# Selective-scan block with residual, followed by a top-two mixture-of-experts layer

A Trainium2 kernel in raw Bass, and a series of changes to it. Each change is traced through the code, then its result is given.

The first phase walks `B` = 4 batches. PE projects the inputs, ACT and Vector apply the convolution and SiLU, Pool normalises rows with `normalise`, and `exps`, `soft`, `logs`, `gap` and `total` form a softplus per channel tile `q` in `p_e`, `p_dt` and the PSUM banks `DTP`. The second phase runs `DT` * `NS` = 64 scan steps per batch: ACT writes decays into `HS`, Vector scans, Vector and Pool multiply by C, and PE sums into `Y`, while the previous batch's rows pass through normalisation, router and shared expert. The last phase handles `UNITS` = 47 blocks of 128 routed rows, gathered and scattered by Pool, with expert weights loaded by SP and cut by Vector's `split` into a high and a low part. Each engine runs its own instruction stream, and semaphore counts, some of them in lines left out, order one stream against another.

## The inputs

The reference program's inputs, by name, type and shape:

~~~text
x: float32 [4, 512, 512]
ctx_1024: float32 [4, 512, 256]
L0_xattn_in_proj_w: float32 [512, 256]
L0_xattn_conv_w: float32 [512, 1, 4]
L0_xattn_conv_b: float32 [512]
L0_xattn_x_proj_w: float32 [48, 512]
L0_xattn_dt_proj_w: float32 [512, 16]
L0_xattn_dt_proj_b: float32 [512]
L0_xattn_A_log: float32 [512, 16]
L0_xattn_D: float32 [512]
L0_ffn_gate_w: float32 [16, 512]
L0_ffn_w_gate_up: float32 [16, 512, 704]
L0_ffn_w_down: float32 [16, 352, 512]
L0_ffn_shared_gate_up: float32 [512, 1408]
L0_ffn_shared_down: float32 [704, 512]
~~~

## The kernel

This version passes the check below. Parts that the changes do not touch are left out, as marked.

~~~python
import concourse.bass as bass
from concourse import mybir
from contextlib import ExitStack
F32 = mybir.dt.float32
I32 = mybir.dt.int32
U32 = mybir.dt.uint32
F32R = mybir.dt.float32r
ALU = mybir.AluOpType
ACT = mybir.ActivationFunctionType
AX = mybir.AxisListType
P = 128
B, L = 4, 512
DM, H = 256, 512
DT, NE = H // P, 16
NS, RK = 16, 16
NX = RK + 1 + 2 * NS
I = 352
IT = [(0, 128), (128, 128), (256, 96)]
KH = H // P
T = B * L
NT = T // P
TB = L // P
K = 2
UNITS = T * K // P + NE - 1
SPARE = 2 * P
EPS = 1e-5
GRP = 4
NG = NS // GRP
STEPS = DT * NS
RING_H, RING_G, RING_P = 3, 6, 2
POOL_N = (1, 5, 9, 13)
DVE_N = tuple(n for n in range(NS) if n not in POOL_N)
ORDER = (0, 2, 3, 1, 4, 6, 7, 5, 8, 10, 11, 9, 12, 14, 15, 13)
NV, NP = len(DVE_N), len(POOL_N)
SKIP_AT, DU_AT = 8, 2
EXPS_AT, SOFT_AT, LOGS_AT, GAP_AT, CLEAR_AT = (3, 4, 5, 6), (5, 6, 7, 8), 8, (10, 11, 12, 13), 10
RSTD_AFTER = 1
BEYOND = 2240
SWISH_AFTER = 1
SPLIT = 10
PE_AT = (1, 1, 2, 4, 4, 4, 4, 5, 5, 5, 6, 8, 8, 8, 8, 9, 10)
LATE_AT = (0, 0, 0, 0, 1, 2, 3, 4, 5, 6, 6, 6, 6, 6, 6, 6, 6)
XN_TURN_AT = (12, 9)
GATE_AT, HT_AT, XN_AT, XNT_AT = 9, 4, (14, 10), (15, 15)
TAKE_AT, LOGITS_AT, GATED_AT, HIDDEN_AT, STATS_AT, ADD_AT = 2, 5, 4, (12, 15), (8, 1), 15
# ... lines 46 to 49 left out
def by_vector(n):
    return sum(m < n for m in DVE_N)
def by_pool(n):
    return sum(m < n for m in POOL_N)
def program(nc, x, ctxT, inT, convw, convb, xpT, dtT, dtb, alog, dskip, gateT, wgu, wdn, sgu, sdn, out):
    bc_d = nc.dram_tensor("bc_scratch", [B, 2 * NS, L], F32, kind="Internal").ap()
    u_d = nc.dram_tensor("u_scratch", [B, P, DT, L], F32, kind="Internal").ap()
    dt_d = nc.dram_tensor("dt_scratch", [B, P, DT, L], F32, kind="Internal").ap()
    sz_d = nc.dram_tensor("silu_z_scratch", [B, P, DT, L], F32, kind="Internal").ap()
    x1_d = nc.dram_tensor("x1_scratch", [T, H], F32, kind="Internal").ap()
    xn_d = nc.dram_tensor("xn_scratch", [T + SPARE, H], F32, kind="Internal").ap()
    def batch_rows(t, b):
        return t[bass.ds(b * L, L), :].rearrange("(t p) h -> p t h", p=P)
    with ExitStack() as stack:
        def sb(name, shape, dt=F32):
            return stack.enter_context(nc.sbuf_tensor(name, shape, dt))
        def sem(name):
            return stack.enter_context(nc.semaphore(name))
        bank = [stack.enter_context(nc.psum_tensor(f"bank{i}", [P, 512], F32)) for i in range(8)]
        XIN, XDB, DTP = bank[0:2], bank[2], bank[4:8]
        SZT = ((bank[3], bank[3], bank[2], bank[3]), (bank[3], bank[2], bank[3], bank[2]))
        HS, Y, GU, YO, TP = bank[0:3], bank[3], bank[4:6], bank[6], bank[7]
        G, U = GU
        LG = YO[:, 0:NE]
        RANK, TOT, TABLE = bank[0], bank[3], bank[7]
        TX, TH, ROUNDED = bank[3], bank[7], bank[0:3]
# ... lines 76 to 92 left out
        def psb(name, shape, dt=F32):
            return pre.enter_context(nc.sbuf_tensor(name, shape, dt))
# ... lines 95 to 116 left out
        dbu = scan.enter_context(nc.sbuf_tensor("dbu", [P, NS, L], F32))
        gs = scan.enter_context(nc.sbuf_tensor("gs", [P, RING_G, L], F32))
# ... lines 119 to 141 left out
        def msb(name, shape, dt=F32):
            return slots.enter_context(nc.sbuf_tensor(name, shape, dt))
# ... lines 144 to 153 left out
        e_gu1 = raw.enter_context(nc.sbuf_tensor("e_gu1", [P, KH, 2 * I], F32))
# ... lines 155 to 192 left out
        bcs = both.enter_context(nc.sbuf_tensor("bcs", [P, 2, NS, L], F32))
# ... lines 194 to 250 left out
        def held(eng):
            eng.sem_inc(waits_passed)
        def from_one(eng, count):
            eng.sem_inc(count, 1)
        def wait(eng, sem_, count):
            if count > 0:
                eng.wait_ge(sem_, count)
        @block.sync
        def _(sp):
            for count in (out_stored, xn0_stored, xn1_stored):
                from_one(sp, count)
            def load_ctx(b):
                wait(sp, xin_ready, (b - 1) * DT)
                sp.dma_start(p_ctx[b % 2][:], ctxT[b:b + 1].rearrange("a (t p) l -> p (a t) l", p=P)).then_inc(ctx_loaded, 16)
            def load_x(b):
                wait(sp, z_turned, (b - 1) * TB)
                sp.dma_start(p_x[b % 2][:], batch_rows(x, b)).then_inc(z_loaded[b % 2], 16)
            def dt_store(b):
                sp.wait_ge(dt_ready, b * DT + DT)
                sp.dma_start(dt_d[b:b + 1].rearrange("a p t l -> p (a t) l"), p_dt[:]).then_inc(dt_stored, 16)
            def sz_store(b):
                sp.wait_ge(sz_ready, b * TB + TB)
                sp.dma_start(sz_d[b:b + 1].rearrange("a p t l -> p (a t) l"), p_sz[:]).then_inc(sz_stored, 16)
# ... lines 274 to 279 left out
            def load_bc(b, g, which):
                dst, row, done = ((Bs, 0, b_loaded), (Cs, NS, c_loaded))[which]
                src = bc_d[bass.ds(b, 1), row + g * GRP:row + (g + 1) * GRP, :].rearrange("a n l -> a (n l)")
                sp.dma_start(dst[:, g * GRP:(g + 1) * GRP, :].rearrange("p n l -> p (n l)"),
                             src.to_broadcast([P, GRP * L])).then_inc(done[g], 16)
            def load_dtu(b, q):
                par = q % 2
# ... lines 287 to 349 left out
            def xt_load(j, jb):
                sp.wait_ge(x1_stored, jb * 16 * DT + 16 * DT)
                sp.dma_start(xt[:, j[1], :], x1_d[bass.ds(j[0] * P, P), :]).then_inc(xt_loaded[j[1]], 16)
# ... lines 353 to 355 left out
            def out_store(f):
                sp.wait_ge(down_added, 1 + f[0] + 1)
                sp.dma_start(out[bass.ds(f[0] * P, P), :], xt[:, (f[1] + 2) % 4, :]).then_inc(out_stored, 16)
            def slot(b, q, rows, last=False):
                i = b * DT + q
                later = not (isinstance(b, int) and b == 0 and q == 0)
                more = later and not (last and q == DT - 1)
                nb, nq = (b, q + 1) if q < DT - 1 else (b + 1, 0)
                new_bc = q == DT - 1 and not last
                j = ((b - 1) * DT + q, q)
                if more:
                    sp.wait_ge(exp_done, i * NS)
                    sp.wait_ge(w_ready, i)
                    sp.wait_ge(du_ready, i)
                    held(sp)
                    load_dtu(nb, nq)
                if new_bc:
                    for g in range(NG):
                        sp.wait_ge(dbu_ready, i * NG + g + 1)
                        load_bc(b + 1, g, 0)
                if later:
                    x1_store(*((b, q - 1) if q else (b - 1, DT - 1)), i - 1)
                if more:
                    sp.wait_ge(x1_stored, i * 16)
                    held(sp)
                    load_xsz(nb, nq)
                if rows:
                    sp.wait_ge(out_stored, 1 + j[0] * 16)
                    held(sp)
                    if q == 0:
                        xt_load(j, b - 1)
                    if q < TB - 1:
                        xt_load((j[0] + 1, q + 1), b - 1)
                if new_bc:
                    for g in range(NG):
                        sp.wait_ge(g_ready, i * NV + by_vector(g * GRP + GRP))
                        sp.wait_ge(gp_ready, i * NP + by_pool(g * GRP + GRP))
                        load_bc(b + 1, g, 1)
                        if rows and g == 2:
                            out_store(j)
                            xn_store(j)
                elif rows:
                    out_store(j)
                    xn_store(j)
# ... lines 400 to 409 left out
            with sp.Fori(1, B - 1) as b:
                for q in range(DT):
                    slot(b, q, True)
            for q in range(DT):
                slot(B - 1, q, True, last=True)
            def load_gu(e, ring):
                sp.dma_start(e_gu[ring][:], wgu[bass.ds(e, 1)].rearrange("a (t p) n -> p (a t) n", p=P)).then_inc(gu_loaded[ring], 16)
            def load_dn(e):
                sp.dma_start(e_dn[:, 0:2, :], wdn[bass.ds(e, 1), 0:2 * P, :].rearrange("a (t p) n -> p (a t) n", p=P)).then_inc(dn_loaded, 16)
                sp.dma_start(e_dn[0:IT[2][1], 2, :], wdn[bass.ds(e, 1), 2 * P:I, :].rearrange("a p n -> (a p) n")).then_inc(dn_loaded, 16)
            x1_store(B - 1, DT - 1, B * DT - 1)
            first = NT - TB
            sp.wait_ge(out_stored, 1 + first * 16)
            for q in range(2):
                xt_load((first + q, q), B - 1)
            out_store((first, 0))
            sp.wait_ge(out_stored, 1 + (first + 1) * 16)
            xt_load((first + 2, 2), B - 1)
            xn_store((first, 0))
            out_store((first + 1, 1))
            sp.wait_ge(out_stored, 1 + (first + 2) * 16)
            xt_load((NT - 1, TB - 1), B - 1)
            sp.wait_ge(ymm_done, B * STEPS)
            load_gu(0, 0)
            load_dn(0)
            for q in range(1, TB):
                xn_store((first + q, q))
            for f in range(first + 2, NT + 1):
                out_store((f, f % TB))
            def next_expert(e, ring):
                if not (isinstance(e, int) and e == 1):
                    sp.wait_ge(gu_split, e - 1)
                    held(sp)
                load_gu(e, ring)
                sp.wait_ge(dn_split, e)
                held(sp)
                load_dn(e)
            sp.wait_ge(tables_ready, 1)
            next_expert(1, 1)
# ... lines 449 to 456 left out
        def _(pe):
# ... lines 458 to 461 left out
            def x_in(b, q):
                if q == 0:
                    pe.wait_ge(ctx_loaded, b * 16 + 16)
                wait(pe, conv_done, b * DT + q - 1)
                for t in range(2):
                    last = mm(XIN[q % 2][:], p_in[:, t, q * P:(q + 1) * P], p_ctx[b % 2][:, t, :], start=t == 0, stop=t == 1)
                last.then_inc(xin_ready, 1)
            def z_turn(b, q):
                pe.wait_ge(z_norm, b * TB + q + 1)
                final = b == B - 1
                if q == 0:
                    wait(pe, sz_ready, b * TB)
                elif q == (1 if final else 2):
                    pe.wait_ge(xd_copied, b + (not final))
                else:
                    pe.wait_ge(sz_ready, b * TB + ((0, 1, 0, 2), (0, 0, 1, 2))[final][q])
# ... lines 478 to 480 left out
            def x_dbl(b):
                wait(pe, sz_ready, b * TB + TB * (b == B - 1))
                for q in range(DT):
                    pe.wait_ge(u_ready, b * DT + q + 1)
                    last = mm(XDB[0:NX, :], p_xp[:, q, :], p_u[:, q, :], start=q == 0, stop=q == DT - 1)
                last.then_inc(xd_ready, 1)
            def dt_in(b, q):
                pe.wait_ge(xd_copied, b + 1)
                wait(pe, dt_ready, (b - 1) * DT + q + 1)
                mm(DTP[q][:], p_dtw[:, q * P:(q + 1) * P], p_xd[0:RK + 1, :], start=True, stop=True).then_inc(dtp_ready, 1)
            for q in range(DT):
                x_in(0, q)
# ... lines 493 to 521 left out
            def y_sum(b, q, m):
# ... lines 523 to 531 left out
                else:
                    pe.wait_ge(g_ready, i * NV + by_vector(n) + 1)
                    tile = gs[:, (q * NV + by_vector(n)) % RING_G, :]
                add_turned(tile, m == 0, m == NS - 1).then_inc(ymm_done, 1)
            def xn_turn(j, x1_count):
                pe.wait_ge(xn_ready, j[0] + 1)
# ... lines 538 to 549 left out
            def shared(f, routed, residual=False):
                at = (f[1] + 2) % 4
                lhs = [f_xnT[:, at, t * P:(t + 1) * P] for t in range(KH)]
                def rows_in(c, half):
                    dst, off, done = GU[c], half * 2 * I + c * I, (gate_ready, up_ready)[half]
                    def piece(ts):
# ... lines 556 to 564 left out
                        if ts[-1] == KH - 1:
                            last.then_inc(done, 1)
                    return [lambda: piece([0, 1]), lambda: piece([2, 3])]
                def turn(c):
# ... lines 569 to 587 left out
            def slot(b, q, rows):
                i = b * DT + q
                late, early = [], []
                if rows:
                    f = ((b - 1) * DT + q, q)
                    late = shared(f, f[0] + 1, residual=True)[SPLIT:]
                    early = shared((f[0] + 1, (q + 1) % TB), f[0] + 1)[:SPLIT]
                elif q == DT - 1:
                    early = shared((0, 0), 0)[:SPLIT]
                if rows:
                    router(f, f[0], f[0])
                for piece in early[0:PE_AT[0]] + late[0:LATE_AT[0]]:
                    piece()
                for n in range(NS):
                    y_sum(b, q, n)
                    for piece in early[PE_AT[n]:PE_AT[n + 1]] + late[LATE_AT[n]:LATE_AT[n + 1]]:
                        piece()
                    if rows and n == XN_TURN_AT[q > 0]:
                        xn_turn(f, i)
            for q in range(DT):
                if q == DT - 1:
                    pe.wait_ge(weights_loaded, 16 * 7)
                    pe.wait_ge(dummy_ready, 1)
                    pe.wait_ge(dt_ready, B * DT)
                slot(0, q, False)
            with pe.Fori(1, B) as b:
                for q in range(DT):
                    slot(b, q, True)
            def whole(f, routed):
                for piece in shared(f, routed):
                    piece()
# ... lines 619 to 650 left out
            def in_parts(dst, lhs, rhs, first, final):
# ... lines 652 to 654 left out
                return mm(dst, a_lo, w_hi, start=False, stop=final)
            def up(k, par, half, e, ring):
                if half == 0:
                    pe.wait_ge(xT_split, k + 1)
                pe.wait_ge((gate_split, gu_split)[half], e + 1)
                dst, done, free = ((G, eg_ready, esg_ready), (U, eu_ready, eu_taken))[half]
                pe.wait_ge(free, k)
                for t in range(KH):
                    w = [a[:, bass.ds(ring, 1), t, half * I:(half + 1) * I].rearrange("p a n -> p (a n)") for a in (e_gu_hi, e_gu_lo)]
                    rows = [a[:, par, t * P:(t + 1) * P] for a in (e_xT_hi, e_xT_lo)]
                    last = in_parts(dst[:, 0:I], rows, w, t == 0, t == KH - 1)
                last.then_inc(done, 1)
            def h_turn(k):
                pe.wait_ge(eh_ready, k + 1)
# ... lines 669 to 671 left out
                last.then_inc(ehT_ready, 1)
            def down(k, e, ring):
                pe.wait_ge(hT_split, k + 1)
                pe.wait_ge(dn_split, e + 1)
                pe.wait_ge(ey_taken, 1 + k)
                for t in range(3):
                    n = IT[t][1]
                    w = [a[0:n, bass.ds(ring, 1), t, :].rearrange("p a n -> p (a n)") for a in (e_dn_hi, e_dn_lo)]
                    last = in_parts(YO[:], [a[0:n, t, :] for a in (e_hT_hi, e_hT_lo)], w, t == 0, t == 2)
                last.then_inc(ey_ready, 1)
            rest = shared((NT + 1, 1), NT + 1)
            for piece in rest[:SPLIT - 2]:
# ... lines 684 to 714 left out
        def _(act):
# ... lines 716 to 719 left out
            def conv_first(b, q):
                act.wait_ge(xin_ready, b * DT + q + 1)
                f(p_acc[:, q, :], XIN[q % 2][:], ACT.Identity, scale=c_conv[:, q, 3:4], bias=c_convb[:, q:q + 1]).then_inc(acc_ready, 1)
            def conv_again(b, q):
                act.wait_ge(u_ready, (b - 1) * DT + q + 1)
                conv_first(b, q)
            def silu_u(b):
                wait(act, u_stored, b * 16)
                for q in range(DT):
                    act.wait_ge(conv_done, b * DT + q + 1)
                    f(p_u[:, q, :], p_acc[:, q, :], ACT.Silu).then_inc(u_ready, 1)
            def silu_z(b, q):
                if q == 0:
                    wait(act, sz_stored, b * 16)
                act.wait_ge(z_turned, b * TB + q + 1)
                f(p_sz[:, q, :], SZT[b == B - 1][q][:], ACT.Silu).then_inc(sz_ready, 1)
            def xd_copy(b):
                act.wait_ge(xd_ready, b + 1)
                wait(act, bc_stored, b * 16)
                f(p_xd[:], XDB[0:NX, :], ACT.Identity, bias=ident[0:NX, RK:RK + 1]).then_inc(xd_copied, 1)
            def exps(b, q):
                act.wait_ge(dtp_ready, b * DT + q + 1)
                wait(act, gap_ready, (b - 1) * DT + q + 1)
                f(p_e[:, q, :], DTP[q][:], ACT.Abs).then_inc(abs_done, 1)
                act.wait_ge(abs_done, b * DT + q + 1)
                f(p_e[:, q, :], p_e[:, q, :], ACT.Exp, scale=-1.0).then_inc(e_ready, 1)
            def logs(b):
                for q in range(DT):
                    act.wait_ge(wm_ready, b * DT + q + 1)
                    f(p_e[:, q, :], DTP[q][:], ACT.Ln, bias=1.0).then_inc(ln_ready, 1)
            for q in range(DT):
                conv_first(0, q)
            for b in range(B - 1):
                silu_u(b)
                conv_again(b + 1, 0)
                conv_again(b + 1, 1)
                silu_z(b, 0)
                xd_copy(b)
                silu_z(b, 1)
                conv_again(b + 1, 2)
                silu_z(b, 2)
                silu_z(b, 3)
                if b == 0:
                    act.wait_ge(const_loaded, 16 * 7)
                    f(c_a[:], c_alog[:], ACT.Exp).then_inc(a_exp, 1)
# ... lines 765 to 773 left out
            def decay(b, q, n):
                k = q * NS + n
                if not (isinstance(b, int) and b == 0 and k < RING_H):
                    m = last_in_bank(k)
                    if m % NS in POOL_N:
                        act.wait_ge(scan_done, b * STEPS + m + 1)
                    else:
                        act.wait_ge(g_ready, (b * DT + m // NS) * NV + by_vector(m % NS) + 1)
# ... lines 782 to 786 left out
            def skip(b, q):
                i = b * DT + q
                act.wait_ge(u_loaded[q % 2], b * 32 + (q // 2) * 16 + 16)
                if not (isinstance(i, int) and i == 0):
                    act.wait_ge(ymm_done, (i - 1) * NS + SKIP_AT + 1)
                f(m_du[:], m_u[:, q % 2, :], ACT.Identity, scale=c_d[:, q:q + 1], bias=zero[:]).then_inc(du_ready, 1)
            def gate(fx, c):
                act.wait_ge(gate_ready, 2 * fx[0] + c + 1)
                act.wait_ge(h_ready, 1 + 2 * fx[0])
                f(f_sg[:, c, :], GU[c][:, 0:I], ACT.Tanh, scale=0.5)
                f(f_g[:, c, :], GU[c][:, 0:I], ACT.Copy, scale=0.5).then_inc(sg_ready, 1)
                act.wait_ge(sg_ready, 2 * fx[0] + c + 1)
                f(f_sg[:, c, :], f_sg[:, c, :], ACT.Identity, bias=1.0).then_inc(raised, 1)
            def hT_copy(fx, c):
                act.wait_ge(hT_ready, 1 + 2 * fx[0] + c + 1)
# ... lines 802 to 804 left out
            def xn(j, stored):
                act.wait_ge(norm_ready, j[0] + 1)
                act.wait_ge(xn_stored[j[1] % 2], 1 + stored)
                act.wait_ge(xnT_ready, 1 + j[0] - (isinstance(j[0], int) and j[0] > 0))
                f(f_xn[:, j[1] % 2, :], xt[:, j[1], :], ACT.Identity, scale=f_rs[:, j[1]:j[1] + 1], bias=f_nm[:, j[1]:j[1] + 1]).then_inc(xn_ready, 1)
            def xnT_copy(j, past):
                act.wait_ge(xnT_ready, 1 + j[0] + 1)
# ... lines 812 to 819 left out
            def slot(b, q, rows):
                j = ((b - 1) * DT + q, q)
                first = isinstance(b, int) and b == 0 and q == 0
                for n in range(NS):
                    decay(b, q, n)
                    if first and n == 1:
                        xd_copy(B - 1)
                    if first and n in EXPS_AT:
                        exps(B - 1, EXPS_AT.index(n))
                    if first and n == LOGS_AT:
                        logs(B - 1)
                    if rows and n == ADD_AT:
                        row_out(j)
                    if rows and n == LOGITS_AT:
                        lg_copy(j)
                    if n == DU_AT:
                        skip(b, q)
                    if rows and n == HT_AT:
                        hT_copy(j, 0)
                        hT_copy(j, 1)
                    if n == GATE_AT:
                        for c in range(2):
                            if rows:
                                gate((j[0] + 1, (q + 1) % TB), c)
                            elif q == DT - 1:
                                gate((0, 0), c)
                    if rows and n == XN_AT[q > 0]:
                        xn(j, ((b - 1) * 2 + q // 2) * 16)
                    if rows and n == XNT_AT[q > 0]:
                        xnT_copy(j, j[0])
# ... lines 850 to 863 left out
            def xn_of(q):
                xn((first + q, q), ((first + q) // 2) * 16)
            def xnT_of(q):
                xnT_copy((first + q, q), first + q - 1)
# ... lines 868 to 888 left out
            def x_copy(k, par):
# ... lines 890 to 892 left out
                if k > 1:
                    act.wait_ge(eu_ready, 1 + k - 1)
                f(e_xT[:], TX[:], ACT.Copy)
                f(e_xT_hi[:, par, :], TX[:], ACT.Copy).then_inc(exT_copied, 1)
# ... lines 897 to 901 left out
            def up_of(k):
                act.wait_ge(eu_ready, 1 + k + 1)
                f(e_u[:], U[:, 0:I], ACT.Copy).then_inc(eu_taken, 1)
            def h_copy(k):
                act.wait_ge(ehT_ready, k + 1)
                if k:
                    act.wait_ge(hT_split, k)
                act.wait_ge(ey_ready, 1 + k)
                src = TH[:, 0:3 * P].rearrange("p (t j) -> p t j", j=P)
                f(e_hT[:], src, ACT.Copy)
                f(e_hT_hi[:], src, ACT.Copy).then_inc(ehT_copied, 1)
            def weigh(k, par):
                act.wait_ge(ey_ready, 1 + k + 1)
                if k > 1:
                    act.wait_ge(scattered, (k - 1) * 16)
                f(e_y[:, par, :], YO[:], ACT.Identity, scale=t_w[:, k:k + 1], bias=zero[:]).then_inc(ey_taken, 1)
            def step(k, par):
                if k < UNITS - 1:
# ... lines 920 to 936 left out
        def _(pool):
# ... lines 938 to 944 left out
            pool.wait_ge(pool_step, 2)
            g.affine_select(out=ident[:], in_=ident[:], compare_op=ALU.not_equal, fill=1.0, base=0,
                            pattern=[[-1, P]], channel_multiplier=1).then_inc(consts_made, 1)
            g.affine_select(out=upper[:], in_=upper[:], compare_op=ALU.is_gt, fill=0.0, base=0,
                            pattern=[[1, P]], channel_multiplier=-1).then_inc(consts_made, 1)
            g.iota(iota_row[:], [[1, P]], base=0, channel_multiplier=0, allow_small_or_imprecise_dtypes=True).then_inc(consts_made, 1)
            g.iota(part[:], [[0, 1]], base=0, channel_multiplier=1, allow_small_or_imprecise_dtypes=True).then_inc(tables_made, 1)
            pool.wait_ge(consts_made, 7)
            def normalise(b):
                pool.wait_ge(z_var, b + 1)
                g.tensor_tensor(p_rs[:], p_ve[:], halves[:], ALU.pow).then_inc(z_rstd, 1)
                pool.wait_ge(z_rstd, b + 1)
                for q in range(TB):
                    row = p_x[b % 2][:, q, :]
                    g.tensor_scalar(row, row, p_mv[:, q, 0:1], p_rs[:, q:q + 1], ALU.subtract, ALU.mult).then_inc(z_norm, 1)
            for b in range(B):
                normalise(b)
            def slot(b, q, rows):
                i = b * DT + q
                pool.wait_ge(u_loaded[q % 2], b * 32 + (q // 2) * 16 + 16)
                pool.wait_ge(d_loaded[q % 2], b * 32 + (q // 2) * 16 + 16)
                if not (isinstance(i, int) and i == 0):
                    pool.wait_ge(dbu_ready, i * NG)
                g.tensor_tensor(m_w[:, 0, :], m_u[:, q % 2, :], m_dt[:, q % 2, :], ALU.mult).then_inc(w_ready, 1)
                pool.wait_ge(w_ready, i + 1)
                for gr in range(NG):
                    if isinstance(i, int) and i == 0:
                        for done, count in (((xin_ready, B * DT),), ((u_ready, B * DT),), ((u_stored, 16 * B), (xd_ready, B)), ((sz_stored, 16 * B),))[gr]:
                            pool.wait_ge(done, count)
                    else:
                        times_c(*((b, q - 1) if q else (b - 1, DT - 1)), POOL_N[gr])
                    pool.wait_ge(b_loaded[gr], b * 16 + 16)
                    if not (isinstance(b, int) and i == 0):
                        pool.wait_ge(scan_done, (i - 1) * NS + gr * GRP + GRP)
                    part_ = dbu[:, gr * GRP:(gr + 1) * GRP, :]
                    w = m_w[:, 0:1, :].to_broadcast([P, GRP, L])
                    g.tensor_tensor(part_, Bs[:, gr * GRP:(gr + 1) * GRP, :], w, ALU.mult).then_inc(dbu_ready, 1)
                    if rows and gr == SWISH_AFTER:
                        swish(((b - 1) * DT + q, q))
                    if rows and q == 1 and gr == RSTD_AFTER:
                        rstd(((b - 1) * DT, 0))
                if rows and q:
                    rstd(((b - 1) * DT + q, q))
            def times_c(b, q, n):
# ... lines 989 to 991 left out
                if not (isinstance(i, int) and i == 0 and at < RING_P):
                    j, m = (i, POOL_N[at - RING_P]) if at >= RING_P else (i - 1, POOL_N[at - RING_P + NP])
                    pool.wait_ge(ymm_done, j * NS + ORDER.index(m) + 1)
                g.tensor_tensor(g_p[:, at % RING_P, :], h_p[:, at % RING_P, :], Cs[:, n, :], ALU.mult).then_inc(gp_ready, 1)
            def swish(f):
# ... lines 997 to 1026 left out
            def gather(k):
                par = k % 2
                if k > 1:
                    pool.wait_ge(ex_ready, k - 1)
                    pool.wait_ge(gx_loaded[par], k // 2 * 16)
                pool.indirect_dma_start(e_x[:, par, :], None, xn_d, bass.IndirectOffsetOnAxis(ap=t_tok[:, k:k + 1], axis=0)).then_inc(gx_loaded[par], 16)
            def split_rows(k):
                par = k % 2
                pool.wait_ge(exT_copied, k + 1)
                g.tensor_tensor(e_xT_lo[:, par, :], e_xT[:], e_xT_hi[:, par, :].bitcast(F32), ALU.subtract).then_inc(xT_split, 1)
            def hidden_of(k):
                pool.wait_ge(esg_ready, k + 1)
                pool.wait_ge(eu_taken, k + 1)
                if k:
                    pool.wait_ge(ehT_ready, k)
                g.tensor_tensor(e_h[:, 0:I], e_sg[:], e_u[:], ALU.mult).then_inc(eh_ready, 1)
            def split_hidden(k):
                pool.wait_ge(ehT_copied, k + 1)
                g.tensor_tensor(e_hT_lo[:], e_hT[:], e_hT_hi[:].bitcast(F32), ALU.subtract).then_inc(hT_split, 1)
            def scatter(k):
                if k:
                    pool.wait_ge(scattered, k * 16)
                pool.wait_ge(ey_taken, 1 + k + 1)
                pool.indirect_dma_start(out, bass.IndirectOffsetOnAxis(ap=t_tok[:, k:k + 1], axis=0), e_y[:, k % 2, :], None,
                                        compute_op=ALU.add).then_inc(scattered, 16)
            gather(0)
            gather(1)
            g.memset(e_h[:, I:3 * P], 0.0)
            split_rows(0)
            gather(2)
            pool.wait_ge(out_stored, 1 + 16 * (NT + 2))
            for k in range(UNITS):
                if k < UNITS - 1:
                    split_rows(k + 1)
                if k + 3 < UNITS:
                    gather(k + 3)
                if k:
                    split_hidden(k - 1)
                hidden_of(k)
                if k > 1:
                    scatter(k - 2)
            scatter(UNITS - 2)
            split_hidden(UNITS - 1)
            scatter(UNITS - 1)
            pool.wait_ge(scattered, 16 * UNITS)
        @block.vector
        def _(dve):
            v = nc.vector
            for count in (h_ready, down_added, ey_taken):
                from_one(dve, count)
            dve.wait_ge(conv_loaded, 16 * 2)
            def z_stats(b):
                dve.wait_ge(z_loaded[b % 2], b // 2 * 16 + 16)
                for t in range(TB):
                    last = v.bn_stats(p_st[:, t, :], p_x[b % 2][:, t, :])
                last.then_inc(zstat_done, 1)
                dve.wait_ge(zstat_done, b * 2 + 1)
                wait(dve, z_norm, b * TB)
                for t in range(TB):
                    last = v.bn_aggr(p_mv[:, t, :], p_st[:, t, :])
                last.then_inc(zstat_done, 1)
                dve.wait_ge(zstat_done, b * 2 + 2)
                v.tensor_scalar(p_ve[:], p_mv[:, :, 0:2][:, :, 1], EPS, None, ALU.add).then_inc(z_var, 1)
            def taps(b, q):
                dve.wait_ge(acc_ready, b * DT + q + 1)
                for back in range(1, 4):
                    if back > 1:
                        dve.wait_ge(tap_done, (b * DT + q) * 2 + back - 1)
                    a = p_acc[:, q, back:L]
                    ins = v.scalar_tensor_tensor(a, XIN[q % 2][:, 0:L - back], c_conv[:, q, 3 - back:4 - back], a, ALU.mult, ALU.add)
                    ins.then_inc(tap_done if back < 3 else conv_done, 1)
            def soft(b, q):
                dve.wait_ge(e_ready, b * DT + q + 1)
                wait(dve, dt_stored, b * 16)
                v.scalar_tensor_tensor(p_dt[:, q, :], DTP[q][:], 0.0, p_e[:, q, :], ALU.max, ALU.add).then_inc(sum_ready, 1)
                dve.wait_ge(sum_ready, b * DT + q + 1)
                v.tensor_scalar(DTP[q][:], p_e[:, q, :], 1.0, 1.0, ALU.add, ALU.subtract).then_inc(wm_ready, 1)
            def gap(b, q):
                dve.wait_ge(ln_ready, b * DT + q + 1)
                v.tensor_tensor(DTP[q][:], p_e[:, q, :], DTP[q][:], ALU.subtract).then_inc(gap_ready, 1)
            def total(b, q):
                dve.wait_ge(gap_ready, b * DT + q + 1)
                v.scalar_tensor_tensor(p_dt[:, q, :], DTP[q][:], 0.0, p_dt[:, q, :], ALU.min, ALU.add).then_inc(dt_ready, 1)
            taps(0, 0)
            taps(0, 1)
            z_stats(0)
            taps(0, 2)
            taps(0, 3)
            z_stats(1)
            for b in range(B - 1):
                for q in range(3):
                    taps(b + 1, q)
                soft(b, 0)
                taps(b + 1, 3)
                for q in range(1, DT):
                    soft(b, q)
                if b == 0:
                    dve.wait_ge(a_exp, 1)
                    v.tensor_scalar(c_a[:], c_a[:], -1.0, None, ALU.mult).then_inc(a_ready, 1)
                if b + 2 < B:
                    z_stats(b + 2)
                for q in range(DT):
                    gap(b, q)
                for q in range(DT):
                    total(b, q)
            def scan(b, q, n):
                k = q * NS + n
                if n % GRP == 0:
                    dve.wait_ge(dbu_ready, (b * DT + q) * NG + n // GRP + 1)
                dve.wait_ge(exp_done, b * STEPS + k + 1)
                h = HS[k % RING_H][:]
                to = h
                if n in POOL_N:
                    i, at = b * DT + q, by_pool(n)
                    if not (isinstance(i, int) and i == 0 and at < RING_P):
                        dve.wait_ge(gp_ready, i * NP + at - RING_P + 1)
                    to = h_p[:, at % RING_P, :]
                v.tensor_tensor_scan(to, h, dbu[:, n, :], 0.0, ALU.mult, ALU.add).then_inc(scan_done, 1)
            def times_c(b, q, n):
                k, i, at = q * NS + n, b * DT + q, by_vector(n)
                dve.wait_ge(scan_done, b * STEPS + k + 1)
                if n % GRP == 0:
                    dve.wait_ge(c_loaded[n // GRP], b * 16 + 16)
                if isinstance(i, int) and i == 0 and at < RING_G:
                    dve.wait_ge(z_turned, TB * (B - 1))
                    dve.wait_ge(dtp_ready, DT * (B if at >= RING_G - 2 else B - 1))
                else:
                    j, m = (i, DVE_N[at - RING_G]) if at >= RING_G else (i - 1, DVE_N[at - RING_G + NV])
                    dve.wait_ge(ymm_done, j * NS + ORDER.index(m) + 1)
                v.tensor_tensor(gs[:, (q * NV + at) % RING_G, :], HS[k % RING_H][:], Cs[:, n, :], ALU.mult).then_inc(g_ready, 1)
            def take_y(b, i, q, copied):
                dve.wait_ge(ymm_done, (i + 1) * NS)
                dve.wait_ge(xnT_copied, 1 + copied)
                dve.wait_ge(s_loaded[q % 2], b * 32 + (q // 2) * 16 + 16)
                v.tensor_tensor(TP[:], Y[:], m_szT[:, q % 2, :], ALU.mult).then_inc(y_taken, 1)
            def gated(b, i, q):
                par = q % 2
                dve.wait_ge(y_taken, i + 1)
                dve.wait_ge(x_loaded[par], b * 32 + (q // 2) * 16 + 16)
                v.tensor_tensor(m_x[:, par], m_x[:, par], TP[:].rearrange("p (t j) -> p t j", t=TB), ALU.add).then_inc(x1_ready, 1)
            def stats(j, jb):
                at = j[1]
                dve.wait_ge(xt_loaded[at], jb * 16 + 16)
                v.bn_stats(f_st[:, at, :], xt[:, at, :]).then_inc(tstat_done, 1)
                dve.wait_ge(tstat_done, j[0] * 2 + 1)
                held(dve)
                v.bn_aggr(f_mv[:, at, :], f_st[:, at, :]).then_inc(tstat_done, 1)
                dve.wait_ge(tstat_done, j[0] * 2 + 2)
                v.tensor_scalar(f_ve[:, at:at + 1], f_mv[:, at, 1:2], EPS, None, ALU.add).then_inc(var_ready, 1)
            def hidden(f, c):
                dve.wait_ge(swish_ready, 2 * f[0] + c + 1)
                dve.wait_ge(up_ready, 2 * f[0] + c + 1)
                dve.wait_ge(hT_ready, 1 + 2 * f[0])
                v.tensor_tensor(f_h[:, c, :], f_sg[:, c, :], GU[c][:, 0:I], ALU.mult).then_inc(h_ready, 1)
            def add_shared(f):
                dve.wait_ge(down_ready, 1 + f[0] + 1)
                row = xt[:, (f[1] + 2) % 4, :]
                v.tensor_tensor(row, row, YO[:], ALU.add).then_inc(down_added, 1)
            def clear():
                dve.wait_ge(dt_stored, 16 * B)
# ... lines 1187 to 1189 left out
            def slot(b, q, rows):
                i = b * DT + q
                later = not (isinstance(b, int) and b == 0 and q == 0)
                j = ((b - 1) * DT + q, q)
                for n in range(NS):
                    scan(b, q, n)
                    if isinstance(b, int) and b == 0:
                        if q == 0 and n in SOFT_AT:
                            soft(B - 1, SOFT_AT.index(n))
                        if q == 0 and n in GAP_AT:
                            gap(B - 1, GAP_AT.index(n))
                        if q == 0 and n - 1 in GAP_AT:
                            total(B - 1, GAP_AT.index(n - 1))
                        if q == 2 and n == CLEAR_AT:
                            clear()
                    if n and n - 1 in DVE_N:
                        times_c(b, q, n - 1)
                    if n == TAKE_AT and later:
                        take_y(*((b, i - 1, q - 1) if q else (b - 1, i - 1, DT - 1)), i - DT if rows else 0)
                    if n == GATED_AT and later:
                        gated(*((b, i - 1, q - 1) if q else (b - 1, i - 1, DT - 1)))
                    for c in range(2):
                        if n == HIDDEN_AT[c]:
                            if rows:
                                hidden((j[0] + 1, (q + 1) % TB), c)
                            elif q == DT - 1:
                                hidden((0, 0), c)
                    if rows:
                        if n == STATS_AT[q > 0]:
                            stats(j, b - 1)
                times_c(b, q, NS - 1)
            for q in range(DT):
                slot(0, q, False)
            with dve.Fori(1, B) as b:
                for q in range(DT):
                    slot(b, q, True)
            take_y(B - 1, B * DT - 1, DT - 1, NT - TB)
            gated(B - 1, B * DT - 1, DT - 1)
            def whole(f):
                for c in range(2):
                    hidden(f, c)
                add_shared(f)
            first = NT - TB
            add_shared((first, 0))
            for q in range(TB - 1):
                stats((first + q, q), B - 1)
            whole((first + 1, 1))
            stats((NT - 1, TB - 1), B - 1)
            whole((first + 2, 2))
            done = [0]
            def link(ins):
                done[0] += 1
                ins.then_inc(route_step, 1)
                dve.wait_ge(route_step, done[0])
            dve.wait_ge(lg_copied, 1 + NT + 1)
            lg = logits[:, 1:NT + 1, :]
            by_tile = [P, NT, NE]
            link(v.reduce_max(r_mx[:], lg, AX.X))
            v.tensor_tensor(r_e[:], lg, r_mx[:].unsqueeze(2).to_broadcast(by_tile), ALU.subtract).then_inc(rt_max, 1)
            dve.wait_ge(rt_exp, 1)
            link(v.reduce_sum(r_sum[:], r_e[:], AX.X))
# ... lines 1251 to 1263 left out
            link(last)
            v.tensor_tensor(r_ms[:], r_m[:, 0], r_m[:, 1], ALU.add).then_inc(rt_mask, 1)
            whole((first + 3, 3))
            dve.wait_ge(rt_rank, 2)
# ... lines 1268 to 1318 left out
            PIECES = 2 * KH + 3
            def split(e, ring, end):
                gate, up = [[(P, t, half * I, I) for t in range(KH)] for half in range(2)]
                dn = [(n, t, 0, H) for t, (r, n) in enumerate(IT)]
                at = 0
                for raw, hi, lo, loaded, used, done, pieces in (
                        (e_gu[ring], e_gu_hi, e_gu_lo, gu_loaded[ring], eu_ready, gate_split, gate),
                        (e_gu[ring], e_gu_hi, e_gu_lo, gu_loaded[ring], eu_ready, gu_split, up),
                        (e_dn, e_dn_hi, e_dn_lo, None, ey_ready, dn_split, dn)):
                    def rounded(j):
                        n, t, c, w = pieces[j]
                        if at + j > 2:
                            dve.wait_ge(lo_done, e * PIECES + at + j - 2)
                        v.tensor_copy(ROUNDED[(at + j) % 3][0:n, 0:w].bitcast(F32R), raw[0:n, t, c:c + w]).then_inc(rounded_done, 1)
                    def parts(j):
                        n, t, c, w = pieces[j]
                        hi_part = ROUNDED[(at + j) % 3]
                        dve.wait_ge(rounded_done, e * PIECES + at + j + 1)
                        v.tensor_copy(hi[0:n, ring, t, c:c + w], hi_part[0:n, 0:w].bitcast(F32R))
                        v.tensor_tensor(lo[0:n, ring, t, c:c + w], raw[0:n, t, c:c + w], hi_part[0:n, 0:w], ALU.subtract).then_inc(lo_done, 1)
                    if loaded is None:
                        dve.wait_ge(dn_loaded, (e + 1) * 32)
                    else:
                        dve.wait_ge(loaded, (e - ring) * 8 + 16)
                    rounded(0)
                    if end is not None:
                        dve.wait_ge(used, 1 + end)
                    for j in range(len(pieces)):
                        if j + 1 < len(pieces):
                            rounded(j + 1)
                        parts(j)
                    dve.wait_ge(lo_done, e * PIECES + at + len(pieces))
                    dve.sem_inc(done, 1)
                    at += len(pieces)
# ... lines 1353 to 1360 left out
_INS = ["x", "ctxT", "inT", "convw", "convb", "xpT", "dtT", "dtb", "alog", "dskip", "gateT", "wgu", "wdn", "sgu", "sdn"]
def kernel(x, ctx_1024, L0_xattn_in_proj_w, L0_xattn_conv_w, L0_xattn_conv_b, L0_xattn_x_proj_w, L0_xattn_dt_proj_w,
# ... lines 1363 to 1367 left out
    def by_channel(a):
        a = np.asarray(a)
        return a.reshape(DT, P, -1).transpose(1, 0, 2)
# ... lines 1371 to 1381 left out
    for name in _INS:
        arrays[f"in_{name}"] = np.ascontiguousarray(data[name])
        args.append(nc.dram_tensor(f"in_{name}", list(data[name].shape), F32, kind="ExternalInput").ap())
    out = nc.dram_tensor("out_rows", [T + SPARE, H], F32, kind="ExternalOutput").ap()
# ... lines 1386 to 1389 left out
~~~

## The check

Each version is built for the chip and then run in the instruction-level simulator with its race detector on. The run must end, and the outputs must be finite and agree with the reference within bounds. A version can fail by a data race (a PSUM bank conflict among them), a semaphore race, a deadlock, NaN or inf, wrong values, a read of memory that it has not written, or a refusal by the build. The simulator fills memory that was never written with NaN and refuses most reads of bytes that still belong to an earlier tile.

## Change 1, to the kernel above

~~~diff
--- before.py
+++ after.py
@@ -739,7 +739,7 @@
                 f(p_xd[:], XDB[0:NX, :], ACT.Identity, bias=ident[0:NX, RK:RK + 1]).then_inc(xd_copied, 1)
             def exps(b, q):
                 act.wait_ge(dtp_ready, b * DT + q + 1)
-                wait(act, gap_ready, (b - 1) * DT + q + 1)
+                wait(act, dt_ready, (b - 1) * DT + q + 1)
                 f(p_e[:, q, :], DTP[q][:], ACT.Abs).then_inc(abs_done, 1)
                 act.wait_ge(abs_done, b * DT + q + 1)
                 f(p_e[:, q, :], p_e[:, q, :], ACT.Exp, scale=-1.0).then_inc(e_ready, 1)
~~~

The change makes `exps`, for every batch after the first, wait on `dt_ready` instead of `gap_ready`, at the same count, before it writes `p_e[:, q, :]`. Two things are to be checked: whether `dt_ready` at `(b - 1) * DT + q + 1` implies that `gap(b - 1, q)` has finished reading `p_e[:, q, :]`, and whether `total(b - 1, q)` can complete without anything that `exps(b, q)` produces.

`gap(b, q)` on Vector reads `p_e[:, q, :]` and `DTP[q][:]` and adds one to `gap_ready`. `total(b, q)` first runs `dve.wait_ge(gap_ready, b * DT + q + 1)`, and adds one to `dt_ready` when it completes. For batch 0 and q = 2 both counts are 3. So `dt_ready` at `(b - 1) * DT + q + 1` stands for a finished `total(b - 1, q)`, which started only after `gap(b - 1, q)` had read `p_e[:, q, :]`. For b = 0 the count lies between -3 and 0, and `wait` issues nothing.

What `exps(b, q)` produces is awaited as `e_ready` in `soft(b, q)`. Vector issues that in pass b, or in `slot(0, 0)` for b = 3, behind `total(b - 1, q)` in either case. ACT meets no new obstacle: the preceding line waits for `dtp_ready` at `b * DT + q + 1`, and `dt_in(b, q)` issues that matmul only after `wait(pe, dt_ready, (b - 1) * DT + q + 1)`. The new wait asks for a count already reached, so it closes no circle.

Verdict: it passes the check.

Result: the version passed the check.

## Change 2, to the kernel above

~~~diff
--- before.py
+++ after.py
@@ -746,7 +746,7 @@
             def logs(b):
                 for q in range(DT):
                     act.wait_ge(wm_ready, b * DT + q + 1)
-                    f(p_e[:, q, :], DTP[q][:], ACT.Ln, bias=1.0).then_inc(ln_ready, 1)
+                    f(p_e[:, q, :], p_wm[:, q, :] if b < B - 1 else DTP[q][:], ACT.Ln, bias=1.0).then_inc(ln_ready, 1)
             for q in range(DT):
                 conv_first(0, q)
             for b in range(B - 1):
@@ -957,8 +957,16 @@
                 for q in range(TB):
                     row = p_x[b % 2][:, q, :]
                     g.tensor_scalar(row, row, p_mv[:, q, 0:1], p_rs[:, q:q + 1], ALU.subtract, ALU.mult).then_inc(z_norm, 1)
-            for b in range(B):
-                normalise(b)
+            def gaps(b):
+                for q in range(DT):
+                    pool.wait_ge(ln_ready, b * DT + q + 1)
+                    g.tensor_tensor(p_e[:, q, :], p_e[:, q, :], p_wm[:, q, :], ALU.subtract).then_inc(gap_ready, 1)
+            normalise(0)
+            normalise(1)
+            for b in range(B - 1):
+                if b + 2 < B:
+                    normalise(b + 2)
+                gaps(b)
             def slot(b, q, rows):
                 i = b * DT + q
                 pool.wait_ge(u_loaded[q % 2], b * 32 + (q // 2) * 16 + 16)
@@ -1100,13 +1108,18 @@
                 wait(dve, dt_stored, b * 16)
                 v.scalar_tensor_tensor(p_dt[:, q, :], DTP[q][:], 0.0, p_e[:, q, :], ALU.max, ALU.add).then_inc(sum_ready, 1)
                 dve.wait_ge(sum_ready, b * DT + q + 1)
-                v.tensor_scalar(DTP[q][:], p_e[:, q, :], 1.0, 1.0, ALU.add, ALU.subtract).then_inc(wm_ready, 1)
+                if b < B - 1:
+                    wait(dve, gap_ready, (b - 1) * DT + q + 1)
+                    v.tensor_scalar(p_wm[:, q, :], p_e[:, q, :], 1.0, 1.0, ALU.add, ALU.subtract).then_inc(wm_ready, 1)
+                else:
+                    v.tensor_scalar(DTP[q][:], p_e[:, q, :], 1.0, 1.0, ALU.add, ALU.subtract).then_inc(wm_ready, 1)
             def gap(b, q):
                 dve.wait_ge(ln_ready, b * DT + q + 1)
                 v.tensor_tensor(DTP[q][:], p_e[:, q, :], DTP[q][:], ALU.subtract).then_inc(gap_ready, 1)
             def total(b, q):
                 dve.wait_ge(gap_ready, b * DT + q + 1)
-                v.scalar_tensor_tensor(p_dt[:, q, :], DTP[q][:], 0.0, p_dt[:, q, :], ALU.min, ALU.add).then_inc(dt_ready, 1)
+                least = p_e[:, q, :] if b < B - 1 else DTP[q][:]
+                v.scalar_tensor_tensor(p_dt[:, q, :], least, 0.0, p_dt[:, q, :], ALU.min, ALU.add).then_inc(dt_ready, 1)
             taps(0, 0)
             taps(0, 1)
             z_stats(0)
@@ -1125,8 +1138,6 @@
                     v.tensor_scalar(c_a[:], c_a[:], -1.0, None, ALU.mult).then_inc(a_ready, 1)
                 if b + 2 < B:
                     z_stats(b + 2)
-                for q in range(DT):
-                    gap(b, q)
                 for q in range(DT):
                     total(b, q)
             def scan(b, q, n):
~~~

For all batches but the last, the change keeps `soft`'s second result in `p_wm` and moves the subtraction to Pool's `gaps`, in place in `p_e`, where `total` reads it. Two things are to be checked: whether `p_e[:, q, :]` stays intact until `total(b, q)` has read it, and whether the order of `normalise(b + 2)` and `gaps(b)` lets Pool and Vector both advance.

In batch b < 3, `logs` writes `p_e[:, q, :]` after `wm_ready`, `gaps` rewrites it after `ln_ready` at `b * DT + q + 1`, and `total` reads it after `gap_ready` at the same count. The next writer is `exps(b + 1, q)`. Its `gap_ready` wait covers only `gaps`, but its `dtp_ready` wait needs the matmul of `dt_in(b + 1, q)`, which follows `wait(pe, dt_ready, (b - 1) * DT + q + 1)` with its own b: `total(b, q)` has completed. In `p_wm`, `soft(b, q)` waits for the previous batch's `gaps`.

Pool's order is `normalise` 0, 1, 2, `gaps(0)`, `normalise(3)`, `gaps(1)`, `gaps(2)`. `normalise(2)` needs `z_var` 3 from `z_stats(2)`, which Vector issues before `total(0, 0)` and which needs `z_norm` 8, from `normalise` 0 and 1. In pass 1, `soft(1, q)` needs `gaps(0)`, already ahead of `normalise(3)`, and `z_stats(3)` needs `z_norm` 12, also ahead. Pool supplies `gap_ready` 1 to 12; Vector's `gap(3, q)` adds 13 to 16 after `total(2, 3)` awaited 12. Both engines advance.

Verdict: it passes the check.

Result: the version passed the check.

## Change 3, on top of change 2

This one passes the check and is taken as given; later changes start from it.

~~~diff
--- before.py
+++ after.py
@@ -739,7 +739,7 @@
                 f(p_xd[:], XDB[0:NX, :], ACT.Identity, bias=ident[0:NX, RK:RK + 1]).then_inc(xd_copied, 1)
             def exps(b, q):
                 act.wait_ge(dtp_ready, b * DT + q + 1)
-                wait(act, gap_ready, (b - 1) * DT + q + 1)
+                wait(act, dt_ready, (b - 1) * DT + q + 1)
                 f(p_e[:, q, :], DTP[q][:], ACT.Abs).then_inc(abs_done, 1)
                 act.wait_ge(abs_done, b * DT + q + 1)
                 f(p_e[:, q, :], p_e[:, q, :], ACT.Exp, scale=-1.0).then_inc(e_ready, 1)
~~~

## Change 4, on top of change 3

~~~diff
--- before.py
+++ after.py
@@ -1139,6 +1139,8 @@
                 if b + 2 < B:
                     z_stats(b + 2)
                 for q in range(DT):
+                    gap(b, q)
+                for q in range(DT):
                     total(b, q)
             def scan(b, q, n):
                 k = q * NS + n
~~~

The change adds Vector calls of `gap(b, q)` before the `total` calls of each batch but the last, while Pool's `gaps(b)` stays. Two things are to be checked: whether the `gap_ready` count that `total(b, q)` awaits implies that `gaps` has written `p_e[:, q, :]`, and whether `gap`'s read of `p_e[:, q, :]` is ordered against the in-place write by `gaps`.

Vector's `gap(0, 0)` waits for `ln_ready` 1 and adds one to `gap_ready`; Pool's `gaps(0)` at q = 0 waits for the same `ln_ready` 1 and adds one to the same semaphore. `total(0, 0)` awaits `gap_ready` 1. Vector has issued four `gap` calls ahead of it, so its own increments can carry counts 1 to 4 and all four totals of batch 0 with Pool contributing nothing. Pool reaches `gaps(0)` behind `normalise(2)`, whose `z_var` 3 orders it after Vector's `z_stats(2)` and no further. `total(0, 0)` can therefore read `p_e[:, 0, :]` while it still holds the logarithm, and Pool's write to those bytes is unordered against that read.

`gap(0, 0)` reads `p_e[:, 0, :]` too, with no wait between it and `gaps`. The same Pool write offends against both reads; `total` is the later of the two on Vector, hence the last read that the write follows. A further fault comes a batch later: `soft(1, q)` takes these inflated counts as leave to overwrite `p_wm`.

Verdict: it fails with a data race.

Result: the version failed with a data race.

~~~text
RaceCondition: Single-core race (core 0)
WRITE(p_e) without proper synchronization with prior op READ(p_e) which is DVE instruction #65, but this WRITE is only synchronized with DVE instructions through #60.
Prior Instruction I-6717 : DVE TensorScalarPtr wait:S[gap_ready]>=1 out=[dt.float32@p_dt_set:[[2048, 128], [1, 512]]] in=[dt.float32@p_e_set:[[2048, 128], [1, 512]], 0, dt.float32@p_dt_set:[[2048, 128], [1, 512]]] op0=AluOpType.min reverse0=False op1=AluOpType.add reverse1=False apply_transpose=False is_tensor_scalar_addr=False is_scalar_tensor_tensor=True is_tensor_tensor_scan=False negate_second_output=False  update:S[dt_ready]++1
[cut]
~~~
